# A change to a kernel

A Trainium2 kernel in Tile for eight cores. Each change is traced through the code before it is run; then its result is given, and at the end why.

## The inputs

From the reference program:

~~~python
kernel_name = 'mk_perceiver_d1_seqx_r4_af3934'
~~~

The reference program's inputs, by name, type and shape, before any split over the cores:

~~~text
x: bfloat16 [1, 128, 256]
ctx_1024: bfloat16 [1, 12544, 256]
L0_xattn_Wqkv: bfloat16 [768, 256]
L0_xattn_Wout: bfloat16 [256, 256]
L0_xattn_b_out: bfloat16 [256]
L0_xattn_Wgate: bfloat16 [256, 256]
L0_xattn_b_gate: bfloat16 [256]
L0_xattn_gamma: bfloat16 [256]
L0_xattn_beta: bfloat16 [256]
L0_attn_wq: bfloat16 [256, 256]
L0_attn_wk: bfloat16 [256, 256]
L0_attn_wv: bfloat16 [256, 256]
L0_attn_wo: bfloat16 [256, 256]
L0_attn_gq: bfloat16 [256]
L0_attn_gk: bfloat16 [256]
L0_attn_gv: bfloat16 [256]
L0_attn_go: bfloat16 [256]
L0_ffn_w1: bfloat16 [1024, 256]
L0_ffn_b1: bfloat16 [1024]
L0_ffn_w2: bfloat16 [256, 1024]
L0_ffn_b2: bfloat16 [256]
~~~

## The kernel

This version passes the check below. Lines that stand in the diff are not repeated here, as marked.

~~~python
import math
import numpy as np
import ml_dtypes
import concourse.bass as bass
import concourse.tile as tile
from concourse import mybir
BF = mybir.dt.bfloat16
F16 = mybir.dt.float16
F32 = mybir.dt.float32
A = mybir.AluOpType
F = mybir.ActivationFunctionType
AX = mybir.AxisListType
G8 = [list(range(8))]
NK = 1568
# ... lines 15 to 62 stand in the diff
    V, S, P, PE = nc.vector, nc.scalar, nc.gpsimd, nc.tensor
    pid = nc.sync.partition_id()
    with (
        tc.sbuf_pool(name="cst", bufs=1) as cp,
        tc.sbuf_pool(name="wrk", bufs=2) as wp,
        tc.psum_pool(name="ps", bufs=1) as pp,
    ):
        ctr = [0]
        def ct(shape, dt, name):
            return cp.tile(shape, dt, name=name)
        def bank():
            ctr[0] += 1
            return pp.tile([128, 512], F32, name=f"bk{ctr[0]}", tag="bk", bufs=3)
        def spair():
# ... lines 77 to 137 stand in the diff
        P.memset(ones1[:], 1.0)
        onesf = ct([128, 128], F32, "onesf")
        P.memset(onesf[:], 1.0)
        def rsqrt(out, in_, n):
            P.tensor_tensor(out=out, in0=in_, in1=nhalf[:, :n][:in_.shape[0]], op=A.pow)
# ... lines 143 to 206 stand in the diff
        s127 = ct([128, 4], F32, "s127")
        w1T = ct([128, 2, 8, 128], BF, "w1T")
        w2T = ct([128, 8, 256], BF, "w2T")
        def prep_out():
            pt = bank()[:].bitcast(BF)
            for c2 in range(2):
                for o2 in range(2):
                    transp(pt[:, c2 * 256 + o2 * 128:][:, :128], wout[:, o2, c2 * 128:(c2 + 1) * 128])
                    transp(pt[:, 512 + c2 * 256 + o2 * 128:][:, :128], wgate[:, o2, c2 * 128:(c2 + 1) * 128])
            V.tensor_scalar(woT[:, :, 0:256], pt[:, 0:512].rearrange("p (a b) -> p a b", a=2), 0.5, None, op0=A.mult)
            wgT = ct([128, 2, 256], BF, "wgT")
            V.tensor_copy(wgT[:].rearrange("p a b -> p (a b)"), pt[:, 512:1024])
            pg = bank()
            for c2 in range(2):
                for o2 in range(2):
                    PE.matmul(pg[:, c2 * 256:(c2 + 1) * 256], lhsT=wout[:, o2, c2 * 128:(c2 + 1) * 128], rhs=wgT[:, o2], start=(o2 == 0), stop=(o2 == 1))
            V.tensor_copy(woT[:, :, 256:512], pg[:].rearrange("p (a b) -> p a b", a=2))
            pb = bank()
            for o2 in range(2):
                PE.matmul(pb[0:1, 0:256], lhsT=boutc[:, o2:o2 + 1], rhs=wgT[:, o2], start=(o2 == 0), stop=(o2 == 1))
            V.tensor_scalar(brow[:, 0:256], bout[:], 0.5, None, op0=A.mult)
            V.tensor_tensor(out=brow[:, 256:512], in0=pb[0:1, 0:256], in1=bgate[:], op=A.add)
        invs = ct([128, 4], F32, "invs")
        def prep_scale():
            asum = ct([128, 4], F32, "asum")
            V.tensor_reduce(asum[:], w4[:].rearrange("p m t c -> p m (t c)"), axis=AX.X, op=A.add, apply_absolute_value=True)
            pb = bank()
            PE.matmul(pb[:, 0:4], lhsT=onesf[:], rhs=asum[:], start=True, stop=True)
            sw = ct([128, 4], F32, "sw")
            V.tensor_scalar(sw[:], pb[:, 0:4], 1.0 / 65536.0, 1e-5, op0=A.mult, op1=A.max)
            V.reciprocal(invs[:], sw[:])
            V.tensor_scalar(s127[:], sw[:], 1.0 / 127.0, None, op0=A.mult)
            V.tensor_scalar(s127[:, 0:1], s127[:, 0:1], 0.25, None, op0=A.mult)
        def prep_tern(m):
            t1 = wp.tile([128, 512], F16, name="tq1")
            P.tensor_scalar(t1[:], w4[:, m].rearrange("p t c -> p (t c)"), invs[:, m:m + 1], MAGIC, op0=A.mult, op1=A.add)
            t2 = wp.tile([128, 512], F16, name="tq2")
            V.tensor_scalar(t2[:], t1[:], MAGIC + 1.0, MAGIC - 1.0, op0=A.min, op1=A.max)
            t3 = wp.tile([128, 512], BF, name="tq3")
            V.tensor_scalar(t3[:], t2[:], MAGIC, None, op0=A.subtract)
            pt = bank()[:].bitcast(BF)
            for c2 in range(2):
                for o2 in range(2):
                    transp(pt[:, c2 * 256 + o2 * 128:][:, :128], t3[:, o2 * 256 + c2 * 128:][:, :128])
            V.tensor_copy(w4T[:, m].rearrange("p a b -> p (a b)"), pt[:, 0:512])
        al1 = ct([128, 8], F32, "al1")
        al2 = ct([128, 2], F32, "al2")
        bw1 = ct([128, 8, 256], BF, "bw1")
        bw2 = ct([128, 2, 1024], BF, "bw2")
        def prep_f1(hf):
            sl = slice(4 * hf, 4 * hf + 4)
            V.tensor_reduce(al1[:, sl], w1[:, sl], axis=AX.X, op=A.add, apply_absolute_value=True)
            S.activation(bw1[:, sl], w1[:, sl], F.Sign)
            V.tensor_scalar(al1[:, sl], al1[:, sl], 1.0 / 256.0, None, op0=A.mult)
            for t in range(4 * hf, 4 * hf + 4):
                V.tensor_scalar(bw1[:, t], bw1[:, t], al1[:, t:t + 1], None, op0=A.mult)
            for c2 in range(2):
                pt = bank()[:].bitcast(BF)
                for t in range(4):
                    transp(pt[:, t * 128:(t + 1) * 128], bw1[:, 4 * hf + t, c2 * 128:(c2 + 1) * 128])
                V.tensor_copy(w1T[:, c2, sl].rearrange("p a b -> p (a b)"), pt[:, 0:512])
        def prep_f2(d2):
            V.tensor_reduce(al2[:, d2:d2 + 1], w2[:, d2], axis=AX.X, op=A.add, apply_absolute_value=True)
            S.activation(bw2[:, d2], w2[:, d2], F.Sign)
            V.tensor_scalar(bw2[:, d2], bw2[:, d2], al2[:, d2:d2 + 1], 1.0 / 1024.0, op0=A.mult, op1=A.mult)
            pt = bank()[:].bitcast(BF)
# ... lines 273 to 365 stand in the diff
        with tc.collective(replica_groups=G8, shared_outs=[every[:]], sems=1) as cc:
            (recv,) = cc.sems
            inc = cc.remote_dma_broadcast_einops(every[:], mine[:], remote_sem=recv, repeat="R p f -> S p R f")
# ... lines 369 to 375 stand in the diff
        att = ct([128, 16, 16], BF, "att")
        V.tensor_tensor(out=att[:], in0=oh[:, :, 0:16], in1=rl[:].unsqueeze(2).broadcast_to([128, 16, 16]), op=A.mult)
        attf = att[:].rearrange("p h d -> p (h d)")
        pt = bank()[:].bitcast(BF)
        for c2 in range(2):
            transp(pt[:, c2 * 128:(c2 + 1) * 128], attf[:, c2 * 128:(c2 + 1) * 128])
        attT = ct([128, 2, 128], BF, "attT")
        V.tensor_copy(attT[:].rearrange("p a b -> p (a b)"), pt[:, 0:256])
        po = bank()
        PE.matmul(po[:], lhsT=ones1[:], rhs=brow[:], start=True, stop=False)
        for c2 in range(2):
            PE.matmul(po[:], lhsT=attT[:, c2], rhs=woT[:, c2], start=False, stop=(c2 == 1))
        th = ct([128, 256], F32, "th")
        S.activation(th[:], po[:, 256:512], F.Tanh, scale=0.5)
        dd = ct([128, 256], F32, "dd")
        V.tensor_tensor(out=dd[:], in0=po[:, 0:256], in1=resh[:], op=A.subtract)
        uu = ct([128, 256], F32, "uu")
        V.tensor_tensor(out=uu[:], in0=po[:, 0:256], in1=xres[:], op=A.add)
        x1 = ct([128, 256], F32, "x1")
        V.tensor_tensor(out=dd[:], in0=dd[:], in1=th[:], op=A.mult)
        V.tensor_tensor(out=x1[:], in0=dd[:], in1=uu[:], op=A.add)
        mv1 = ct([128, 2], F32, "mv1")
        stats(mv1[:], x1[:])
        v1 = ct([128, 1], F32, "v1")
        V.tensor_scalar(v1[:], mv1[:, 1:2], 1.0 + 1e-6, 1e-11, op0=A.mult, op1=A.add)
        r1 = ct([128, 1], F32, "r1")
        rsqrt(r1[:], v1[:], 1)
        def quant(xg, am, s, s127w, n, name):
            t = ct([128, n], F32, name + "t")
            V.tensor_scalar(t[:], am, s, 1e-5, op0=A.mult, op1=A.max)
            rc = ct([128, n], F32, name + "rc")
            V.reciprocal(rc[:], t[:])
            ef = ct([128, n], F32, name + "ef")
            V.tensor_scalar(ef[:], rc[:], s, 127.0, op0=A.mult, op1=A.mult)
            iv = ct([128, n], F32, name + "iv")
            V.tensor_tensor(out=iv[:], in0=t[:], in1=s127w, op=A.mult)
            y16 = ct([128, n, 256], F16, name + "y16")
            yq = ct([128, n, 256], BF, name + "yq")
            for m in range(n):
                V.tensor_scalar(y16[:, m], xg[:, m], ef[:, m:m + 1], MAGIC, op0=A.mult, op1=A.add)
                V.tensor_scalar(yq[:, m], y16[:, m], MAGIC, iv[:, m:m + 1], op0=A.subtract, op1=A.mult)
            return yq
        xg = ct([128, 3, 256], F32, "xg")
        am = ct([128, 3], F32, "am")
        for m in range(3):
            V.scalar_tensor_tensor(xg[:, m], in0=x1[:], scalar=mv1[:, 0:1], in1=gqkvo[:, m], op0=A.subtract, op1=A.mult)
            V.tensor_reduce(am[:, m:m + 1], xg[:, m], axis=AX.X, op=A.max, apply_absolute_value=True)
        yq = quant(xg, am[:], r1[:], s127[:, 0:3], 3, "q3")
        pt = bank()[:].bitcast(BF)
        for m in range(3):
            for c2 in range(2):
                transp(pt[:, (m * 2 + c2) * 128:][:, :128], yq[:, m, c2 * 128:(c2 + 1) * 128])
        yT = ct([128, 3, 2, 128], BF, "yT")
        for m in range(3):
            (V.tensor_copy if m != 1 else S.copy)(yT[:, m].rearrange("p a b -> p (a b)"), pt[:, m * 256:(m + 1) * 256])
        pq, pk, pv = bank(), bank(), bank()
        for o2 in range(2):
            for c2 in range(2):
                PE.matmul(pq[:, o2 * 128:(o2 + 1) * 128], lhsT=w4T[:, 0, c2, o2 * 128:(o2 + 1) * 128], rhs=yT[:, 0, c2], start=(c2 == 0), stop=(c2 == 1))
                PE.matmul(pk[:, o2 * 128:(o2 + 1) * 128], lhsT=w4T[:, 1, c2, o2 * 128:(o2 + 1) * 128], rhs=yT[:, 1, c2], start=(c2 == 0), stop=(c2 == 1))
        for c2 in range(2):
            PE.matmul(pv[:, 0:256], lhsT=yT[:, 2, c2], rhs=w4T[:, 2, c2], start=(c2 == 0), stop=(c2 == 1))
        qTm = ct([128, 2, 2, 128], BF, "qTm")
        kTs = ct([128, 2, 128], BF, "kTs")
        V.tensor_scalar(qTm[:, :, 0], pq[:, 0:256].rearrange("p (j q) -> p j q", j=2), pm[:, 0:1], None, op0=A.mult)
        S.activation(qTm[:, :, 1], pq[:, 0:256].rearrange("p (j q) -> p j q", j=2), F.Copy, scale=pm[:, 1:2])
        S.copy(kTs[:].rearrange("p j q -> p (j q)"), pk[:, 0:256])
        V2 = ct([128, 16, 17], BF, "V2")
        P.memset(V2[:, :, 16:17], 1.0)
        V.tensor_copy(V2[:, :, 0:16], pv[:, 0:256].rearrange("p (h d) -> p h d", d=16))
        O2 = pp.tile([128, 272], F32, name="O2", tag="O", bufs=1)
        first = True
# ... lines 448 to 454 stand in the diff
                    PE.matmul(sp[:, b, j * 256:(j + 1) * 256], lhsT=kTs[r0:r0 + 32, j], rhs=qTm[r0:r0 + 32, j].rearrange("p e q -> p (e q)"), start=False, stop=(j == 1))
            pb = wp.tile([128, 2, 512], BF, name="pb", bufs=4)
            S.activation(pb[:], sp[:], F.Exp)
            for b in range(2):
                for j in range(2):
                    for e in range(2):
                        h = 8 * j + 2 * (2 * ch + b) + e
                        PE.matmul(O2[:, h * 17:h * 17 + 17], lhsT=pb[:, b, (2 * j + e) * 128:][:, :128], rhs=V2[:, h], start=first, stop=(ch + b + j + e == 4))
                        first = False
        o2h = O2[:].rearrange("p (h d) -> p h d", d=17)
        rl2 = ct([128, 16], F32, "rl2")
        V.reciprocal(rl2[:], o2h[:, :, 16])
        yy = ct([128, 16, 16], F32, "yy")
        V.tensor_tensor(out=yy[:], in0=o2h[:, :, 0:16], in1=rl2[:].unsqueeze(2).broadcast_to([128, 16, 16]), op=A.mult)
        yyf = yy[:].rearrange("p h d -> p (h d)")
        ysq = ct([128, 256], F32, "ysq")
        ssq = ct([128, 1], F32, "ssq")
        S.activation(ysq[:], yyf, F.Square, accum_out=ssq[:])
        v2 = ct([128, 1], F32, "v2")
        V.tensor_scalar(v2[:], ssq[:], 1.0 / 256.0, 1e-6, op0=A.mult, op1=A.add)
        r2 = ct([128, 1], F32, "r2")
        rsqrt(r2[:], v2[:], 1)
        yg = ct([128, 1, 256], F32, "yg")
        am2 = ct([128, 1], F32, "am2")
        V.tensor_tensor(out=yg[:, 0], in0=yyf, in1=gqkvo[:, 3], op=A.mult)
        V.tensor_reduce(am2[:], yg[:, 0], axis=AX.X, op=A.max, apply_absolute_value=True)
        yo = quant(yg, am2[:], r2[:], s127[:, 3:4], 1, "q1")
        pt = bank()[:].bitcast(BF)
        for c2 in range(2):
            transp(pt[:, c2 * 128:(c2 + 1) * 128], yo[:, 0, c2 * 128:(c2 + 1) * 128])
        yoT = ct([128, 2, 128], BF, "yoT")
        V.tensor_copy(yoT[:].rearrange("p a b -> p (a b)"), pt[:, 0:256])
        pw = bank()
        for c2 in range(2):
            PE.matmul(pw[:, 0:256], lhsT=yoT[:, c2], rhs=w4T[:, 3, c2], start=(c2 == 0), stop=(c2 == 1))
        x2 = ct([128, 256], F32, "x2")
        V.tensor_tensor(out=x2[:], in0=pw[:, 0:256], in1=x1[:], op=A.add)
        mv2 = ct([128, 2], F32, "mv2")
        stats(mv2[:], x2[:])
        v3 = ct([128, 1], F32, "v3")
        V.tensor_scalar(v3[:], mv2[:, 1:2], 1e-5, None, op0=A.add)
        r3 = ct([128, 1], F32, "r3")
        rsqrt(r3[:], v3[:], 1)
        xf = ct([128, 256], BF, "xf")
        V.tensor_scalar(xf[:], x2[:], mv2[:, 0:1], r3[:], op0=A.subtract, op1=A.mult)
        pt = bank()[:].bitcast(BF)
        for c2 in range(2):
            transp(pt[:, c2 * 128:(c2 + 1) * 128], xf[:, c2 * 128:(c2 + 1) * 128])
        xfT = ct([128, 2, 128], BF, "xfT")
        V.tensor_copy(xfT[:].rearrange("p a b -> p (a b)"), pt[:, 0:256])
        hp = spair()
        hT = ct([128, 8, 128], BF, "hT")
        for b in range(2):
            PE.matmul(hp[:, b], lhsT=b1[:], rhs=sel[:, b * 512:(b + 1) * 512], start=True, stop=False)
            for t in range(4):
                for c2 in range(2):
                    PE.matmul(hp[:, b, t * 128:(t + 1) * 128], lhsT=w1T[:, c2, 4 * b + t], rhs=xfT[:, c2], start=False, stop=(t == 3 and c2 == 1))
            S.activation(hT[:, 4 * b:4 * b + 4].rearrange("p a b -> p (a b)"), hp[:, b], F.Gelu)
        pf = bank()
        PE.matmul(pf[:, 0:256], lhsT=ones1[:], rhs=b2[:], start=True, stop=False)
        for t in range(8):
            PE.matmul(pf[:, 0:256], lhsT=hT[:, t], rhs=w2T[:, t], start=False, stop=(t == 7))
        ob = ct([128, 256], BF, "ob")
        V.tensor_tensor(out=ob[:], in0=pf[:, 0:256], in1=x2[:], op=A.add)
        nc.sync.dma_start(out=outs[0][0], in_=ob[:])
~~~

## The check

Each version is built for the chip and then run in the instruction-level simulator with its race detector on. The run must end, and the outputs must be finite and agree with the reference within bounds. A version can fail by a data race, a semaphore race, a deadlock, NaN or inf, wrong values, a read of memory that it has not written, or a refusal by the build. The simulator fills memory that was never written with NaN and refuses most reads of bytes that still belong to an earlier tile. Tile gives a tile its slot at its first write; tiles of one tag take their slots in the order in which the code first writes them, while other ready work may be reordered; a deadlock over slots is found when the kernel is built.

## Change 1, to the kernel above

~~~diff
--- before.py
+++ after.py
@@ -15,48 +15,57 @@
 NT = 12
 MAGIC = 1536.0
 def input_shard_spec():
-    return {"ctx_1024": (None, ("core_a", "core_b", "hbm"), None)}
+    return {}
 def _tables():
+    b = ml_dtypes.bfloat16
     inv = 1.0 / 10000.0 ** (np.arange(0, 16, 2) / 16.0)
-    loc = np.concatenate([(np.arange(128)[None, :] * NT + np.arange(NT)[:, None]).reshape(-1), np.arange(NT * 128, NK)])
-    rope = np.zeros((8, 128, NK), np.float32)
+    p = np.arange(128)
+    loc = np.stack([(t // 6) * 768 + p * 6 + t % 6 for t in range(NT)], 1)
+    loct = np.arange(NT * 128, NK)
+    def cs(k):
+        ang = k[..., None] * inv
+        c, s = np.cos(ang), np.sin(ang)
+        return np.concatenate([s, s, c, c], -1)
+    def hat(k, nb):
+        pos = (k + 0.5) / 98.0 - 0.5
+        j0 = np.floor(pos)
+        n0 = (j0 + 1).astype(int) - nb
+        h = np.zeros(k.shape + (16,))
+        np.put_along_axis(h, n0[..., None], (1.0 - (pos - j0))[..., None], -1)
+        np.put_along_axis(h, n0[..., None] + 1, (pos - j0)[..., None], -1)
+        return h
+    pf = p.astype(np.float32)
+    d = np.abs(pf[None, :] - pf[:, None])
+    b128 = np.exp(-d * 0.1) - d * 0.05
+    core = np.zeros((8, 128, 448))
     for c in range(8):
-        ang = (NK * c + loc)[None, :] * inv[:, None]
-        cs, sn = np.cos(ang), np.sin(ang)
-        rope[c] = np.tile(np.concatenate([cs, cs, sn, sn]), (4, 1))
-    pos = (loc + 0.5) / 98.0 - 0.5
-    j0 = np.floor(pos)
-    fr = pos - j0
-    n0 = (j0 + 1).astype(int)
-    wt = np.zeros((32, NK), np.float32)
-    wt[n0, np.arange(NK)] = 1.0 - fr
-    wt[n0 + 1, np.arange(NK)] = fr
-    wt = np.tile(wt, (4, 1))
-    p = np.arange(128, dtype=np.float32)
-    d = np.abs(p[None, :] - p[:, None])
-    b128 = np.exp(-d * 0.1) - d * 0.05
-    bias = np.zeros((8, 32, 512), np.float32)
-    for c in range(8):
-        idx = np.clip(16 * c - 1 + np.arange(18), 0, 127)
-        bias[c, :18] = np.tile(b128[idx], (1, 4))
-    bias = np.tile(bias[:, None], (1, 4, 1, 1)).reshape(8 * 128, 512)
-    angq = np.arange(128)[:, None] * inv[None, :]
+        core[c, :, 0:384] = cs(NK * c + loc).reshape(128, 384)
+        core[c, 0:32, 384:416] = cs(NK * c + loct)
+        for g in range(2):
+            idx = np.clip(16 * c - 1 + 8 * g + np.arange(16), 0, 127)
+            core[c, :, 416 + 16 * g:432 + 16 * g] = b128[idx].T
+    cst = np.zeros((128, C_END), np.uint16)
+    def put(o, v):
+        v = np.ascontiguousarray(v).view(np.uint16)
+        cst[:v.shape[0], o:o + v.shape[1]] = v
+    put(C_IDB, np.eye(128).astype(b))
+    put(C_IDH, np.eye(128).astype(np.float16))
+    angq = p[:, None] * inv[None, :]
     cq, sq = np.cos(angq) * 0.25, np.sin(angq) * 0.25
-    ropeq = np.concatenate([cq, cq, -sq, sq], 1).astype(np.float32)
-    k = np.arange(128)
-    cm = np.where(k[:, None] > k[None, :], -30000.0, 0.0).astype(np.float32)
-    cm = np.tile(cm, (1, 4))
+    put(C_RQ, np.concatenate([cq, cq, -sq, sq], 1).astype(np.float32))
+    h12 = np.stack([hat(loc[:, t], 8 * (t // 6)) for t in range(NT)], 1)
+    put(C_HAT, h12.reshape(128, 192).astype(np.float16))
+    put(C_HTT, hat(loct, 8).astype(np.float16))
     pm = np.zeros((128, 2), np.float32)
-    pm[(k // 16) % 2 == 0, 0] = 1.0
-    pm[(k // 16) % 2 == 1, 1] = 1.0
+    pm[(p // 16) % 2 == 0, 0] = 1.0
+    pm[(p // 16) % 2 == 1, 1] = 1.0
+    put(C_PM, pm)
+    put(C_CM, np.where(p[:, None] > p[None, :], -30000.0, 0.0).astype(b))
     sel = np.zeros((8, 8, 128), np.float32)
     for i in range(8):
         sel[i, i] = 1.0
-    b = ml_dtypes.bfloat16
-    return dict(
-        rope=rope.reshape(1024, NK).astype(np.float16), wt=wt.astype(np.float16),
-        bias=bias.astype(np.float16), ropeq=ropeq, cm=cm.astype(b),
-        ident=np.eye(128, dtype=np.float32).astype(b), pm=pm, sel=sel.reshape(8, 1024).astype(b))
+    return dict(core=core.reshape(1024, 448).astype(np.float16), cst=cst, sel=sel.reshape(8, 1024).astype(b))
+C_IDB, C_IDH, C_RQ, C_HAT, C_HTT, C_PM, C_CM, C_END = 0, 128, 256, 320, 512, 528, 532, 660
 def kernel(tc, ins, outs):
     nc = tc.nc
     T = {k: nc.inline_tensor(v, name="tab_" + k) for k, v in _tables().items()}
@@ -77,61 +86,63 @@
             ctr[0] += 1
             return pp.tile([128, 2, 512], F32, name=f"sp{ctr[0]}", tag="sp", bufs=2)
         ctx = ins["ctx_1024"][0]
+        x_sb = ct([128, 256], BF, "x_sb")
+        cst = ct([128, C_END], mybir.dt.uint16, "cst")
+        wqkv = ct([128, 6, 256], BF, "wqkv")
         cx = ct([128, NT, 256], BF, "cx")
         cxt = ct([32, 256], BF, "cxt")
-        cmain = ctx[0:NT * 128, :].rearrange("(p t) c -> p t c", t=NT)
-        x_sb = ct([128, 256], BF, "x_sb")
-        wqkv = ct([128, 6, 256], BF, "wqkv")
-        ident = ct([128, 128], BF, "ident")
-        rope = ct([128, NK], F16, "rope")
-        wt = ct([128, NK], F16, "wt")
-        bias = ct([128, 512], F16, "bias")
-        ropeq = ct([128, 32], F32, "ropeq")
-        gam = ct([128, 2], BF, "gam")
-        bet = ct([128, 2], BF, "bet")
+        core = ct([128, 448], F16, "core")
+        gb = ct([128, 2, 2], BF, "gb")
+        w4 = ct([128, 4, 2, 256], BF, "w4")
+        wout = ct([128, 2, 256], BF, "wout")
+        wgate = ct([128, 2, 256], BF, "wgate")
+        w1 = ct([128, 8, 256], BF, "w1")
+        w2 = ct([128, 2, 1024], BF, "w2")
+        b1 = ct([8, 128], BF, "b1")
+        b2 = ct([1, 256], BF, "b2")
+        bout = ct([1, 256], BF, "bout")
+        boutc = ct([128, 2], BF, "boutc")
+        bgate = ct([1, 256], BF, "bgate")
+        gqkvo = ct([128, 4, 256], BF, "gqkvo")
+        sel = ct([8, 1024], BF, "sel")
+        ident = cst[:, C_IDB:C_IDB + 128].bitcast(BF)
+        identh = cst[:, C_IDH:C_IDH + 128].bitcast(F16)
+        ropeq = cst[:, C_RQ:C_RQ + 64].bitcast(F32)
+        hat = cst[:, C_HAT:C_HAT + 192].bitcast(F16).rearrange("p (t n) -> p t n", n=16)
+        hatt = cst[0:32, C_HTT:C_HTT + 16].bitcast(F16)
+        pm = cst[:, C_PM:C_PM + 4].bitcast(F32)
+        cm = cst[:, C_CM:C_CM + 128].bitcast(BF)
+        cs = core[:, 0:384].rearrange("p (t s d) -> p t s d", s=2, d=16)
+        cst_t = core[0:32, 384:416].rearrange("p (s d) -> p s d", s=2)
+        bq = core[:, 416:448].rearrange("p (g n) -> p g n", g=2)
+        gam, bet = gb[:, 0], gb[:, 1]
+        def cload(eng, t0, n):
+            g, o = t0 // 6, t0 % 6
+            eng.dma_start(out=cx[:, t0:t0 + n], in_=ctx[bass.ds(pid * NK + 768 * g, 768), :].rearrange("(p t) c -> p t c", t=6)[:, o:o + n])
         nc.scalar.dma_start(out=x_sb[:], in_=ins["x"][0])
-        nc.sync.dma_start(out=cx[:, 0:2], in_=cmain[:, 0:2])
+        nc.scalar.dma_start(out=cst[:], in_=T["cst"][:, :])
         nc.scalar.dma_start(out=wqkv[:], in_=ins["L0_xattn_Wqkv"][:, :].rearrange("(t p) c -> p t c", p=128))
-        nc.sync.dma_start(out=ident[:], in_=T["ident"][:, :])
-        nc.sync.dma_start(out=gam[:], in_=ins["L0_xattn_gamma"][:].rearrange("(t p) -> p t", p=128))
-        nc.sync.dma_start(out=bet[:], in_=ins["L0_xattn_beta"][:].rearrange("(t p) -> p t", p=128))
-        nc.scalar.dma_start(out=ropeq[:], in_=T["ropeq"][:, :])
-        nc.sync.dma_start(out=rope[:], in_=T["rope"][bass.ds(pid * 128, 128), :])
-        nc.sync.dma_start(out=bias[:], in_=T["bias"][bass.ds(pid * 128, 128), :])
-        nc.scalar.dma_start(out=wt[:], in_=T["wt"][:, :])
-        nc.sync.dma_start(out=cx[:, 2:6], in_=cmain[:, 2:6])
-        nc.scalar.dma_start(out=cx[:, 6:12], in_=cmain[:, 6:12])
-        nc.scalar.dma_start(out=cxt[:], in_=ctx[NT * 128:NK, :])
-        cm = ct([128, 512], BF, "cm")
-        nc.sync.dma_start(out=cm[:], in_=T["cm"][:, :])
-        pm = ct([128, 2], F32, "pm")
-        nc.sync.dma_start(out=pm[:], in_=T["pm"][:, :])
-        sel = ct([8, 1024], BF, "sel")
-        nc.sync.dma_start(out=sel[:], in_=T["sel"][:, :])
-        w4 = ct([128, 4, 2, 256], BF, "w4")
+        cload(nc.sync, 0, 2)
+        nc.sync.dma_start(out=gb[:, 0], in_=ins["L0_xattn_gamma"][:].rearrange("(t p) -> p t", p=128))
+        nc.sync.dma_start(out=gb[:, 1], in_=ins["L0_xattn_beta"][:].rearrange("(t p) -> p t", p=128))
+        nc.sync.dma_start(out=core[:], in_=T["core"][bass.ds(pid * 128, 128), :])
+        cload(nc.sync, 2, 4)
+        cload(nc.sync, 6, 6)
+        nc.sync.dma_start(out=cxt[:], in_=ctx[bass.ds(pid * NK + NT * 128, 32), :])
+        nc.sync.dma_start(out=wout[:], in_=ins["L0_xattn_Wout"][:, :].rearrange("(t p) c -> p t c", p=128))
+        nc.sync.dma_start(out=wgate[:], in_=ins["L0_xattn_Wgate"][:, :].rearrange("(t p) c -> p t c", p=128))
+        nc.sync.dma_start(out=boutc[:], in_=ins["L0_xattn_b_out"][:].rearrange("(t p) -> p t", p=128))
+        nc.sync.dma_start(out=bout[:], in_=ins["L0_xattn_b_out"][:].rearrange("(o p) -> o p", o=1))
+        nc.sync.dma_start(out=bgate[:], in_=ins["L0_xattn_b_gate"][:].rearrange("(o p) -> o p", o=1))
         for m, n in enumerate(("wq", "wk", "wv", "wo")):
             nc.sync.dma_start(out=w4[:, m], in_=ins["L0_attn_" + n][:, :].rearrange("(t p) c -> p t c", p=128))
-        wout = ct([128, 2, 256], BF, "wout")
-        wgate = ct([128, 2, 256], BF, "wgate")
-        nc.scalar.dma_start(out=wout[:], in_=ins["L0_xattn_Wout"][:, :].rearrange("(t p) c -> p t c", p=128))
-        nc.scalar.dma_start(out=wgate[:], in_=ins["L0_xattn_Wgate"][:, :].rearrange("(t p) c -> p t c", p=128))
-        w1 = ct([128, 8, 256], BF, "w1")
-        w2 = ct([128, 2, 1024], BF, "w2")
-        nc.scalar.dma_start(out=w1[:], in_=ins["L0_ffn_w1"][:, :].rearrange("(t p) c -> p t c", p=128))
-        nc.scalar.dma_start(out=w2[:], in_=ins["L0_ffn_w2"][:, :].rearrange("(t p) c -> p t c", p=128))
-        b1 = ct([8, 128], BF, "b1")
-        nc.sync.dma_start(out=b1[:], in_=ins["L0_ffn_b1"][:].rearrange("(t p) -> t p", p=128))
-        b2 = ct([1, 256], BF, "b2")
-        nc.sync.dma_start(out=b2[:], in_=ins["L0_ffn_b2"][:].rearrange("(o p) -> o p", o=1))
-        bout = ct([1, 256], BF, "bout")
-        nc.sync.dma_start(out=bout[:], in_=ins["L0_xattn_b_out"][:].rearrange("(o p) -> o p", o=1))
-        boutc = ct([128, 2], BF, "boutc")
-        nc.sync.dma_start(out=boutc[:], in_=ins["L0_xattn_b_out"][:].rearrange("(t p) -> p t", p=128))
-        bgate = ct([1, 256], BF, "bgate")
-        nc.sync.dma_start(out=bgate[:], in_=ins["L0_xattn_b_gate"][:].rearrange("(o p) -> o p", o=1))
-        gqkvo = ct([128, 4, 256], BF, "gqkvo")
+        nc.sync.dma_start(out=w1[:], in_=ins["L0_ffn_w1"][:, :].rearrange("(t p) c -> p t c", p=128))
+        nc.sync.dma_start(out=w2[:], in_=ins["L0_ffn_w2"][:, :].rearrange("(t p) c -> p t c", p=128))
         for m, n in enumerate(("gq", "gk", "gv", "go")):
             nc.sync.dma_start(out=gqkvo[:, m], in_=ins["L0_attn_" + n][:].rearrange("(o p) -> o p", o=1).broadcast_to([128, 256]))
+        nc.sync.dma_start(out=sel[:], in_=T["sel"][:, :])
+        nc.sync.dma_start(out=b1[:], in_=ins["L0_ffn_b1"][:].rearrange("(t p) -> t p", p=128))
+        nc.sync.dma_start(out=b2[:], in_=ins["L0_ffn_b2"][:].rearrange("(o p) -> o p", o=1))
         nhalf = ct([128, 4], F32, "nhalf")
         P.memset(nhalf[:], -0.5)
         ones1 = ct([1, 128], BF, "ones1")
@@ -143,64 +154,6 @@
         def transp(out, in_):
             k = in_.shape[0]
             PE.transpose(out, in_, ident[:k, :k])
-        wkT = ct([128, 2, 16, 32], BF, "wkT")
-        wvT = ct([128, 2, 256], BF, "wvT")
-        wqT = ct([128, 2, 256], BF, "wqT")
-        for c2 in range(2):
-            pt = bank()[:].bitcast(BF)
-            for m in range(6):
-                transp(pt[:, m * 128:(m + 1) * 128], wqkv[:, m, c2 * 128:(c2 + 1) * 128])
-            kt = pt[:, 256:512].rearrange("p (h d) -> p h d", d=16)
-            S.copy(wqT[:, c2], pt[:, 0:256])
-            V.tensor_copy(wkT[:, c2, :, 0:16], kt)
-            V.tensor_scalar(wkT[:, c2, :, 16:24], kt[:, :, 8:16], -1.0, None, op0=A.mult)
-            V.tensor_copy(wkT[:, c2, :, 24:32], kt[:, :, 0:8])
-            S.copy(wvT[:, c2], pt[:, 512:768])
-        def stats(dst, src, np_=128):
-            st = wp.tile([128, 6], F32, name="st", bufs=6)
-            V.bn_stats(st[:np_], src)
-            V.bn_aggr(dst, st[:np_])
-        mvx = ct([128, 2], F32, "mvx")
-        stats(mvx[:], x_sb[:])
-        vv = ct([128, 2], F32, "vv")
-        V.tensor_scalar(vv[:, 0:1], mvx[:, 1:2], 1.0 + 1e-5, 1e-10, op0=A.mult, op1=A.add)
-        V.tensor_scalar(vv[:, 1:2], mvx[:, 1:2], 1e-5, None, op0=A.add)
-        rx = ct([128, 2], F32, "rx")
-        rsqrt(rx[:], vv[:], 2)
-        xq = ct([128, 256], BF, "xq")
-        V.tensor_scalar(xq[:], x_sb[:], mvx[:, 0:1], rx[:, 0:1], op0=A.subtract, op1=A.mult)
-        rxh = ct([128, 1], F32, "rxh")
-        V.tensor_scalar(rxh[:], rx[:, 1:2], 0.5, None, op0=A.mult)
-        resh = ct([128, 256], F32, "resh")
-        V.tensor_scalar(resh[:], x_sb[:], mvx[:, 0:1], rxh[:], op0=A.subtract, op1=A.mult)
-        xres = ct([128, 256], F32, "xres")
-        V.tensor_tensor(out=xres[:], in0=x_sb[:], in1=resh[:], op=A.add)
-        pt = bank()[:].bitcast(BF)
-        xqT = ct([128, 2, 128], BF, "xqT")
-        for c2 in range(2):
-            transp(pt[:, c2 * 128:(c2 + 1) * 128], xq[:, c2 * 128:(c2 + 1) * 128])
-        for c2 in range(2):
-            V.tensor_scalar(xqT[:, c2], pt[:, c2 * 128:(c2 + 1) * 128], gam[:, c2:c2 + 1], bet[:, c2:c2 + 1], op0=A.mult, op1=A.add)
-        qp = bank()
-        for c2 in range(2):
-            PE.matmul(qp[:, 0:256], lhsT=xqT[:, c2], rhs=wqT[:, c2], start=(c2 == 0), stop=(c2 == 1))
-        qh = qp[:, 0:256].rearrange("p (h d) -> p h d", d=16)
-        ra = ct([128, 16, 16], F32, "ra")
-        rb = ct([128, 16, 16], F32, "rb")
-        cosq = ropeq[:, 0:16].unsqueeze(1).broadcast_to([128, 16, 16])
-        snq = ropeq[:, 16:24].unsqueeze(1).broadcast_to([128, 16, 8])
-        spq = ropeq[:, 24:32].unsqueeze(1).broadcast_to([128, 16, 8])
-        V.tensor_tensor(out=ra[:], in0=qh, in1=cosq, op=A.mult)
-        V.tensor_tensor(out=rb[:, :, 0:8], in0=qh[:, :, 8:16], in1=snq, op=A.mult)
-        V.tensor_tensor(out=rb[:, :, 8:16], in0=qh[:, :, 0:8], in1=spq, op=A.mult)
-        qd = ct([128, 16, 32], BF, "qd")
-        V.tensor_tensor(out=qd[:, :, 0:16], in0=ra[:], in1=rb[:], op=A.add)
-        V.tensor_tensor(out=qd[:, :, 16:32], in0=ra[:], in1=rb[:], op=A.add)
-        pt = bank()[:].bitcast(BF)
-        for g in range(4):
-            transp(pt[:, g * 128:(g + 1) * 128], qd[:, 4 * g:4 * g + 4].rearrange("p h d -> p (h d)"))
-        QT = ct([128, 4, 128], BF, "QT")
-        S.copy(QT[:].rearrange("p g q -> p (g q)"), pt[:, 0:512])
         woT = ct([128, 2, 512], BF, "woT")
         brow = ct([1, 512], BF, "brow")
         w4T = ct([128, 4, 2, 256], BF, "w4T")
@@ -273,93 +226,238 @@
             for t in range(8):
                 transp(pt[:, t * 128:(t + 1) * 128], bw2[:, d2, t * 128:(t + 1) * 128])
             V.tensor_copy(w2T[:, :, d2 * 128:(d2 + 1) * 128], pt[:].rearrange("p (a b) -> p a b", a=8))
+        def prep_q():
+            V.tensor_tensor(out=qd[:, 1, :, 0:16], in0=ra[:], in1=rb[:], op=A.add)
+            mkqt(1)
+            V.tensor_scalar(rxh[:], rx[:, 1:2], 0.5, None, op0=A.mult)
+            V.tensor_scalar(resh[:], x_sb[:], mvx[:, 0:1], rxh[:], op0=A.subtract, op1=A.mult)
+            P.tensor_tensor(out=xres[:], in0=x_sb[:], in1=resh[:], op=A.add)
         prep = [prep_out, prep_scale, lambda: prep_tern(0), lambda: prep_tern(1), lambda: prep_tern(2), lambda: prep_tern(3),
                 lambda: prep_f1(0), lambda: prep_f1(1), lambda: prep_f2(0), lambda: prep_f2(1)]
+        def transph(out, in_):
+            k = in_.shape[0]
+            PE.transpose(out, in_, identh[:k, :k])
+        def stats(dst, src, np_=128):
+            st = wp.tile([128, 6], F32, name="st", bufs=6)
+            V.bn_stats(st[:np_], src)
+            V.bn_aggr(dst, st[:np_])
+        kd = ct([128, NT, 16, 32], F16, "kd")
+        kdt = ct([32, 16, 32], F16, "kdt")
+        wkv = ct([128, 2, 768], BF, "wkv")
+        wqT = ct([128, 2, 256], BF, "wqT")
+        qd = ct([128, 2, 16, 32], F16, "qd")
+        QT = ct([128, 2, 4, 128], F16, "QT")
         O = pp.tile([128, 272], F32, name="O", tag="O", bufs=1)
-        def front(tl, n, xin):
-            mv = wp.tile([128, 2, 2], F32, name="mv", bufs=3)
-            for j in range(tl):
-                stats(mv[:n, j], xin(j), n)
-            va = wp.tile([128, 2], F32, name="va", bufs=3)
-            V.tensor_scalar(va[:n, :tl], mv[:n, :tl, 1], 1e-5, None, op0=A.add)
-            rr = wp.tile([128, 2], F32, name="rr", bufs=3)
-            rsqrt(rr[:n, :tl], va[:n, :tl], tl)
-            nm = wp.tile([128, 2], F32, name="nm", bufs=3)
-            V.scalar_tensor_tensor(nm[:n, :tl], in0=mv[:n, :tl, 0], scalar=-1.0, in1=rr[:n, :tl], op0=A.mult, op1=A.mult)
-            xn = wp.tile([128, 2, 256], BF, name="xn", bufs=3)
-            for j in range(tl):
-                P.tensor_scalar(xn[:n, j], xin(j), rr[:n, j:j + 1], nm[:n, j:j + 1], op0=A.mult, op1=A.add)
-            pt = bank()[:].bitcast(BF)
-            for c2 in range(2):
-                for j in range(tl):
-                    transp(pt[:, c2 * 256 + j * n:][:, :n], xn[:n, j, c2 * 128:(c2 + 1) * 128])
-            xT = wp.tile([128, 2, 256], BF, name="xT", bufs=3)
-            for c2 in range(2):
-                V.tensor_scalar(xT[:, c2, :tl * n], pt[:, c2 * 256:][:, :tl * n], gam[:, c2:c2 + 1], bet[:, c2:c2 + 1], op0=A.mult, op1=A.add)
-            return xT
-        def kproj(xT, nk, col):
-            KT = wp.tile([128, 4, 256], BF, name="KT", bufs=3)
-            for j in range(2):
-                kp = bank()
-                for g in (2 * j, 2 * j + 1):
+        mvs, rrs, nms, xns, pts, xTs, KTs, VVs, kps, pbs = {}, {}, {}, {}, {}, {}, {}, {}, {}, {}
+        def nkeys(t):
+            return 32 if t == NT else 128
+        def tiles_of(u):
+            return [NT] if u == 6 else [2 * u, 2 * u + 1]
+        def xin(t):
+            return cxt[:] if t == NT else cx[:, t]
+        def st_stats(t):
+            u, n = t // 2, nkeys(t)
+            if t % 2 == 0:
+                mvs[u] = wp.tile([128, 2, 2], F32, name="mv", bufs=4)
+            stats(mvs[u][:n, t % 2], xin(t), n)
+            if t % 2 == 1 or t == NT:
+                w = len(tiles_of(u))
+                va = wp.tile([128, 2], F32, name="va", bufs=4)
+                V.tensor_scalar(va[:n, :w], mvs[u][:n, :w, 1], 1e-5, None, op0=A.add)
+                rrs[u] = wp.tile([128, 2], F32, name="rr", bufs=4)
+                rsqrt(rrs[u][:n, :w], va[:n, :w], w)
+        def st_nm(u):
+            n, w = nkeys(2 * u), len(tiles_of(u))
+            nms[u] = wp.tile([128, 2], F32, name="nm", bufs=4)
+            V.scalar_tensor_tensor(nms[u][:n, :w], in0=mvs[u][:n, :w, 0], scalar=-1.0, in1=rrs[u][:n, :w], op0=A.mult, op1=A.mult)
+        def st_norm(u, eng):
+            n = nkeys(2 * u)
+            xns[u] = wp.tile([128, 2, 256], BF, name="xn", bufs=3)
+            for j, t in enumerate(tiles_of(u)):
+                if eng is V:
+                    V.tensor_scalar(xns[u][:n, j], xin(t), mvs[u][:n, j, 0:1], rrs[u][:n, j:j + 1], op0=A.subtract, op1=A.mult)
+                else:
+                    P.tensor_scalar(xns[u][:n, j], xin(t), rrs[u][:n, j:j + 1], nms[u][:n, j:j + 1], op0=A.mult, op1=A.add)
+        def st_lnt(u):
+            n = nkeys(2 * u)
+            pts[u] = bank()[:].bitcast(BF)
+            for c2 in range(2):
+                for j in range(len(tiles_of(u))):
+                    transp(pts[u][:, c2 * 256 + j * n:][:, :n], xns[u][:n, j, c2 * 128:(c2 + 1) * 128])
+        def st_xT(u):
+            w = nkeys(2 * u) * len(tiles_of(u))
+            xTs[u] = wp.tile([128, 2, 256], BF, name="xT", bufs=3)
+            for c2 in range(2):
+                V.tensor_scalar(xTs[u][:, c2, :w], pts[u][:, c2 * 256:][:, :w], gamf[:, c2:c2 + 1], betf[:, c2:c2 + 1], op0=A.mult, op1=A.add)
+        def st_k(t):
+            u, j, n = t // 2, t % 2, nkeys(t)
+            kp = kps[t] = bank()
+            for c2 in range(2):
+                PE.matmul(kp[:n, :], lhsT=xTs[u][:, c2, j * 128:j * 128 + n], rhs=wkv[:, c2, 0:512], start=(c2 == 0), stop=(c2 == 1))
+        def st_rope(t):
+            n = nkeys(t)
+            pr = wp.tile([128, 2, 16, 16], F16, name="pr", bufs=3)
+            tab = (cst_t if t == NT else cs[:, t]).unsqueeze(2).broadcast_to([n, 2, 16, 16])
+            V.tensor_tensor(out=pr[:n], in0=kps[t][:n, :].rearrange("p (s h d) -> p s h d", s=2, d=16), in1=tab, op=A.mult)
+            dst = kdt[:, :, 0:16] if t == NT else kd[:, t, :, 0:16]
+            (V if t < 2 else P).tensor_tensor(out=dst, in0=pr[:n, 0], in1=pr[:n, 1], op=A.add)
+        def st_v(t):
+            u, j = t // 2, t % 2
+            vp = bank()
+            if t == NT:
+                for g in range(4):
                     for c2 in range(2):
-                        PE.matmul(kp[:, (g % 2) * nk:][:, :nk], lhsT=wkT[:, c2, 4 * g:4 * g + 4].rearrange("p h d -> p (h d)"), rhs=xT[:, c2, :nk], start=(c2 == 0), stop=(c2 == 1))
-                V.tensor_tensor(out=KT[:, 2 * j:2 * j + 2, :nk], in0=kp[:, 0:2 * nk].rearrange("p (g k) -> p g k", g=2),
-                                in1=rope[:, col:col + nk].unsqueeze(1).broadcast_to([128, 2, nk]), op=A.mult)
-            return KT
-        for pr in range(6):
-            xT = front(2, 128, lambda j: cx[:, 2 * pr + j])
-            KT = kproj(xT, 256, pr * 256)
-            vp = bank()
-            for j in range(2):
-                for c2 in range(2):
-                    PE.matmul(vp[:, j * 256:(j + 1) * 256], lhsT=xT[:, c2, j * 128:(j + 1) * 128], rhs=wvT[:, c2], start=(c2 == 0), stop=(c2 == 1))
-            VV = wp.tile([128, 2, 16, 17], BF, name="VV", bufs=3)
-            P.memset(VV[:, :, :, 16:17], 1.0)
-            V.tensor_copy(VV[:, :, :, 0:16], vp[:].rearrange("p (j h d) -> p j h d", j=2, d=16))
-            for j in range(2):
-                col = (2 * pr + j) * 128
-                for ch in range(2):
-                    sp = spair()
+                        PE.matmul(vp[32 * g:32 * g + 32, 0:64], lhsT=xTs[u][:, c2, 0:32], rhs=wkv[:, c2, 512 + 64 * g:576 + 64 * g], start=(c2 == 0), stop=(c2 == 1))
+                for g in range(4):
+                    S.copy(VT[32 * g:32 * g + 32, 4 * g:4 * g + 4, 0:16], vp[32 * g:32 * g + 32, 0:64].rearrange("p (h d) -> p h d", d=16))
+                return
+            for c2 in range(2):
+                PE.matmul(vp[:, 0:256], lhsT=xTs[u][:, c2, j * 128:(j + 1) * 128], rhs=wkv[:, c2, 512:768], start=(c2 == 0), stop=(c2 == 1))
+            S.copy(VV[:, t % 4, :, 0:16], vp[:, 0:256].rearrange("p (h d) -> p h d", d=16))
+        def st_kt(t):
+            n = nkeys(t)
+            pt = bank()[:].bitcast(F16)
+            src = kdt if t == NT else kd[:, t]
+            for g in range(4):
+                transph(pt[:, g * n:(g + 1) * n], src[:, 4 * g:4 * g + 4].rearrange("p h d -> p (h d)"))
+            KTs[t] = wp.tile([128, 4, 128], F16, name="KT", bufs=3)
+            V.tensor_copy(KTs[t][:, :, 0:n], pt[:, 0:4 * n].rearrange("p (g k) -> p g k", g=4))
+        def st_s(t):
+            gi = min(t // 6, 1)
+            pbs[t] = []
+            for ch in range(2):
+                sp = spair()
+                for g in range(4):
                     for b in range(2):
                         r0 = 32 * (2 * ch + b)
-                        PE.matmul(sp[:, b], lhsT=wt[r0:r0 + 32, col:col + 128], rhs=bias[r0:r0 + 32, :], start=True, stop=False)
-                    for g in range(4):
-                        for b in range(2):
-                            r0 = 32 * (2 * ch + b)
-                            PE.matmul(sp[:, b, g * 128:(g + 1) * 128], lhsT=KT[r0:r0 + 32, g, j * 128:(j + 1) * 128], rhs=QT[r0:r0 + 32, g, :], start=False, stop=(g == 3))
-                    pb = wp.tile([128, 2, 512], BF, name="pb", bufs=4)
-                    S.activation(pb[:], sp[:], F.Exp)
-                    for g in range(4):
-                        for b in range(2):
-                            h = 4 * g + 2 * ch + b
-                            PE.matmul(O[:, h * 17:h * 17 + 17], lhsT=pb[:, b, g * 128:(g + 1) * 128], rhs=VV[:, j, h, :], start=(pr + j + ch + g + b == 0), stop=False)
-            for _ in range(2):
-                if prep:
-                    prep.pop(0)()
-        xT = front(1, 32, lambda j: cxt[:])
-        KT = kproj(xT, 32, NT * 128)
-        vp = bank()
-        for g in range(4):
-            for c2 in range(2):
-                PE.matmul(vp[32 * g:32 * g + 32, 0:64], lhsT=xT[:, c2, 0:32], rhs=wvT[:, c2, 64 * g:64 * g + 64], start=(c2 == 0), stop=(c2 == 1))
+                        if t == NT:
+                            PE.matmul(sp[32 * g:32 * g + 32, b, 0:128], lhsT=KTs[t][r0:r0 + 32, g, 0:32], rhs=QT[r0:r0 + 32, gi, g, :], start=True, stop=True, tile_position=(r0, 32 * g))
+                        else:
+                            PE.matmul(sp[:, b, g * 128:(g + 1) * 128], lhsT=KTs[t][r0:r0 + 32, g, :], rhs=QT[r0:r0 + 32, gi, g, :], start=(g == 0), stop=(g == 3))
+                pb = wp.tile([128, 2, 512], BF, name="pb", bufs=4)
+                w = 128 if t == NT else 512
+                S.activation(pb[:, :, 0:w], sp[:, :, 0:w], F.Exp)
+                pbs[t].append(pb)
+        def st_pv(t):
+            for ch in range(2):
+                pb = pbs[t][ch]
+                if t == NT:
+                    for b in range(2):
+                        i = 2 * ch + b
+                        PE.matmul(O[:].rearrange("p (g i d) -> p g i d", g=4, i=4)[:, :, i], lhsT=pb[:, b, 0:128], rhs=VT[:].rearrange("p (g i) d -> p g i d", i=4)[:, :, i], start=False, stop=(i == 3))
+                    continue
+                for g in range(4):
+                    for b in range(2):
+                        h = 4 * g + 2 * ch + b
+                        PE.matmul(O[:, h * 17:h * 17 + 17], lhsT=pb[:, b, g * 128:(g + 1) * 128], rhs=VV[:, t % 4, h, :], start=(t + ch + g + b == 0), stop=False)
+        VV = ct([128, 4, 16, 17], BF, "VV")
         VT = ct([128, 16, 17], BF, "VT")
+        dmy = ct([1, 2], F32, "dmy")
+        gamf = ct([128, 2], F32, "gamf")
+        betf = ct([128, 2], F32, "betf")
+        S.activation(dmy[:, 0:1], nhalf[0:1, 0:1], F.Exp)
+        P.memset(VV[:, :, :, 16:17], 1.0)
         P.memset(VT[:], 0.0)
         for g in range(4):
             P.memset(VT[32 * g:32 * g + 32, 4 * g:4 * g + 4, 16:17], 1.0)
-            V.tensor_copy(VT[32 * g:32 * g + 32, 4 * g:4 * g + 4, 0:16], vp[32 * g:32 * g + 32, 0:64].rearrange("p (h d) -> p h d", d=16))
-        for ch in range(2):
-            sp = spair()
-            for g in range(4):
-                for b in range(2):
-                    r0 = 32 * (2 * ch + b)
-                    PE.matmul(sp[32 * g:32 * g + 32, b, 0:128], lhsT=wt[r0:r0 + 32, NT * 128:NK], rhs=bias[r0:r0 + 32, 0:128], start=True, stop=False, tile_position=(r0, 32 * g))
-                    PE.matmul(sp[32 * g:32 * g + 32, b, 0:128], lhsT=KT[r0:r0 + 32, g, 0:32], rhs=QT[r0:r0 + 32, g, :], start=False, stop=True, tile_position=(r0, 32 * g))
-            pb = wp.tile([128, 2, 128], BF, name="pbt", bufs=2)
-            S.activation(pb[:], sp[:, :, 0:128], F.Exp)
-            for b in range(2):
-                i = 2 * ch + b
-                PE.matmul(O[:].rearrange("p (g i d) -> p g i d", g=4, i=4)[:, :, i], lhsT=pb[:, b], rhs=VT[:].rearrange("p (g i) d -> p g i d", i=4)[:, :, i], start=False, stop=(i == 3))
+        mvx = ct([128, 2], F32, "mvx")
+        vv = ct([128, 2], F32, "vv")
+        rx = ct([128, 2], F32, "rx")
+        rxh = ct([128, 1], F32, "rxh")
+        xq = ct([128, 256], BF, "xq")
+        resh = ct([128, 256], F32, "resh")
+        xres = ct([128, 256], F32, "xres")
+        xqT = ct([128, 2, 128], BF, "xqT")
+        stats(mvx[:], x_sb[:])
+        V.tensor_scalar(vv[:, 0:1], mvx[:, 1:2], 1.0 + 1e-5, 1e-10, op0=A.mult, op1=A.add)
+        V.tensor_scalar(vv[:, 1:2], mvx[:, 1:2], 1e-5, None, op0=A.add)
+        rsqrt(rx[:], vv[:], 2)
+        st_stats(0)
+        st_stats(1)
+        V.tensor_scalar(xq[:], x_sb[:], mvx[:, 0:1], rx[:, 0:1], op0=A.subtract, op1=A.mult)
+        V.tensor_copy(gamf[:], gam)
+        V.tensor_copy(betf[:], bet)
+        ptq = bank()[:].bitcast(BF)
+        for c2 in range(2):
+            transp(ptq[:, c2 * 128:(c2 + 1) * 128], xq[:, c2 * 128:(c2 + 1) * 128])
+        for c2 in range(2):
+            V.tensor_scalar(xqT[:, c2], ptq[:, c2 * 128:(c2 + 1) * 128], gamf[:, c2:c2 + 1], betf[:, c2:c2 + 1], op0=A.mult, op1=A.add)
+        for t in (0, 1):
+            P.tensor_copy(kd[:, t, :, 16:32], hat[:, t].unsqueeze(1).broadcast_to([128, 16, 16]))
+        st_norm(0, V)
+        for c2 in range(2):
+            pt = bank()[:].bitcast(BF)
+            for m in range(6):
+                transp(pt[:, m * 128:(m + 1) * 128], wqkv[:, m, c2 * 128:(c2 + 1) * 128])
+            kt = pt[:, 256:512].rearrange("p (h d) -> p h d", d=16)
+            k2 = wkv[:, c2, 0:256].rearrange("p (h d) -> p h d", d=16)
+            S.copy(wqT[:, c2], pt[:, 0:256])
+            V.tensor_copy(wkv[:, c2, 256:768], pt[:, 256:768])
+            S.activation(k2[:, :, 0:8], kt[:, :, 8:16], F.Copy, scale=-1.0)
+            S.copy(k2[:, :, 8:16], kt[:, :, 0:8])
+        st_lnt(0)
+        st_xT(0)
+        qp = bank()
+        for c2 in range(2):
+            PE.matmul(qp[:, 0:256], lhsT=xqT[:, c2], rhs=wqT[:, c2], start=(c2 == 0), stop=(c2 == 1))
+        st_k(0)
+        qh = qp[:, 0:256].rearrange("p (h d) -> p h d", d=16)
+        ra = ct([128, 16, 16], F32, "ra")
+        rb = ct([128, 16, 16], F32, "rb")
+        V.tensor_tensor(out=ra[:], in0=qh, in1=ropeq[:, 0:16].unsqueeze(1).broadcast_to([128, 16, 16]), op=A.mult)
+        V.tensor_tensor(out=rb[:, :, 0:8], in0=qh[:, :, 8:16], in1=ropeq[:, 16:24].unsqueeze(1).broadcast_to([128, 16, 8]), op=A.mult)
+        V.tensor_tensor(out=rb[:, :, 8:16], in0=qh[:, :, 0:8], in1=ropeq[:, 24:32].unsqueeze(1).broadcast_to([128, 16, 8]), op=A.mult)
+        st_rope(0)
+        for g in range(2):
+            P.tensor_copy(qd[:, g, :, 16:32], bq[:, g].unsqueeze(1).broadcast_to([128, 16, 16]))
+        V.tensor_tensor(out=qd[:, 0, :, 0:16], in0=ra[:], in1=rb[:], op=A.add)
+        st_k(1)
+        st_v(0)
+        st_kt(0)
+        st_v(1)
+        def mkqt(g):
+            pt = bank()[:].bitcast(F16)
+            for i in range(4):
+                transph(pt[:, i * 128:(i + 1) * 128], qd[:, g, 4 * i:4 * i + 4].rearrange("p h d -> p (h d)"))
+            (V.tensor_copy if g else S.copy)(QT[:, g].rearrange("p g q -> p (g q)"), pt[:, 0:512])
+        mkqt(0)
+        st_rope(1)
+        st_stats(2)
+        st_stats(3)
+        st_nm(1)
+        st_norm(1, V)
+        st_lnt(1)
+        st_xT(1)
+        for t in range(2, NT):
+            P.tensor_copy(kd[:, t, :, 16:32], hat[:, t].unsqueeze(1).broadcast_to([128, 16, 16]))
+            if t == 3:
+                st_stats(4)
+                st_stats(5)
+        P.tensor_copy(kdt[:, :, 16:32], hatt.unsqueeze(1).broadcast_to([32, 16, 16]))
+        fill = [prep_q] + prep
+        for t in range(NT + 2):
+            if t % 2 == 0 and 2 <= t // 2 + 1 <= 6:
+                st_xT(t // 2 + 1)
+            if t <= NT:
+                st_s(t)
+            if t >= 1:
+                st_pv(t - 1)
+            if t % 2 == 0 and 2 <= t // 2 + 2 <= 6:
+                st_nm(t // 2 + 2)
+                st_norm(t // 2 + 2, P)
+            if t + 1 <= NT:
+                st_kt(t + 1)
+            if t + 2 <= NT:
+                st_k(t + 2)
+                st_rope(t + 2)
+                st_v(t + 2)
+            if t % 2 == 1 and 2 <= (t + 3) // 2 <= 6:
+                st_lnt((t + 3) // 2)
+            if t + 6 <= NT:
+                st_stats(t + 6)
+            for _ in range(2 if t % 2 else 1):
+                if fill:
+                    fill.pop(0)()
         mine = ct([128, 272], BF, "mine")
         V.tensor_copy(mine[:], O[:])
         every = ct([128, 8, 272], BF, "every")
@@ -369,7 +467,7 @@
             cc.wait_inc(recv, inc, acquire=[every[:]])
         os_ = bank()
         for r in range(8):
-            PE.matmul(os_[:, 0:272], lhsT=ident[:], rhs=every[:, r], start=(r == 0), stop=(r == 7))
+            PE.matmul(os_[:, 0:272], lhsT=ident, rhs=every[:, r], start=(r == 0), stop=(r == 7))
         oh = os_[:, 0:272].rearrange("p (h d) -> p h d", d=17)
         rl = ct([128, 16], F32, "rl")
         V.reciprocal(rl[:], oh[:, :, 16])
@@ -448,7 +546,7 @@
         for ch in range(2):
             sp = spair()
             for b in range(2):
-                PE.matmul(sp[:, b], lhsT=ident[:], rhs=cm[:], start=True, stop=False)
+                PE.matmul(sp[:, b], lhsT=ident, rhs=cm.unsqueeze(1).broadcast_to([128, 4, 128]), start=True, stop=False)
             for j in range(2):
                 for b in range(2):
                     r0 = 32 * (2 * ch + b)
~~~

### Trace

1. Hunks in order.
- Shard spec becomes `{}`. Tables become `core` [1024,448] f16, `cst` [128,660] u16 and `sel`.
- Loads: packed `cst` with bitcast views; `gb`, `core`; `cload` slices full `ctx` by `pid`; most loads move to the sync queue.
- Old weight and query preparation is removed here and rebuilt lower down.
- `prep_q` is added. K becomes key-major with rope, plus 16 bias dimensions in f16. Stage functions use tags `st, mv, va, rr, nm, xn, xT, pr, KT, pb, bk, sp`. `VV` becomes a fixed 4-slot tile.
- `ident` and `cm` become access patterns; `cm` is broadcast as a matmul operand.

2. Table offsets. IDB 0–128, IDH 128–256, RQ 256–320 (32 fp32), HAT 320–512 (12·16), HTT 512–528, PM 528–532, CM 532–660. RQ starts at byte 512 and PM at byte 1056, both multiples of 4. `put` fills only 32 rows for HTT, and `hatt` reads `cst[0:32]`. The remainder is zeros and the whole array is loaded, so no byte is unwritten.

3. Do keys match tables? `loc[:, t] = (t//6)*768 + p*6 + t%6`. `cload(0,2)`, `(2,4)`, `(6,6)` give g=0 o=0, g=0 o=2, g=1 o=0, with row 768g+6p+o. They agree. The tail starts at 1536 in both. Core 7 ends at 8·1568 = 12544, consistent with an unsharded context. `pid` comes from `nc.sync`, and every load using it is on sync.

4. Does the hat fit 16 columns? For g=0, k=767: pos=7.33, n0=8, n0+1=9. For g=1, k=768: pos=7.34, n0=8−8=0. For k=1567: pos=15.49, n0=8, next 9. Bias row index is `16*c-1+8*g+n`, so the −8 and +8 cancel. The tail uses `gi=min(12//6,1)=1` and `hat(loct, 8)`: agreement.

5. Rope. `wkv` 0:256 holds (−k[8:16], k[0:8]), 256:512 holds k, 512:768 holds v. The table is `[s,s,c,c]`, so s=0 multiplies the rotated part by sin and s=1 the plain part by cos. The sum is the usual rotation. `pr` is [n,2,16,16]; the table view [n,2,16] is unsqueezed at 2. One PSUM input and one SBUF input: legal, with three free dimensions. The following add on P touches only SBUF.

6. Score dimensions: `kd` and `qd` are 32 wide per head, four heads give 128, and `transph` of [128,128] goes into f16 PSUM with an f16 identity. 4·128 f16 is 1 KiB, within a bank. The tail writes `pt[:, g*32:(g+1)*32]` from [32,128], and `KT[:, :, 0:32]` is what `st_s(12)` reads.

7. PSUM flags in `st_s`. For ch, bank b always uses r0=32(2ch+b). g=0 has start and clears the bank's bits; g=1..3 without start overwrite other columns because their bits are clear. The Trainium skill's PSUM page states that rule. Could two row tiles meet in one bank? b=0 and b=1 are different banks, so no. In the tail each g writes its own quadrant with start, row tile fixed per bank; Exp reads columns 0:128 only, all 128 partitions written.

8. O: the start condition `t+ch+g+b == 0` holds only for the first matmul. The tail accumulates with start=False onto written columns. The last stop is at i=3. `VT` is zeroed, ones are put in column 16 per quadrant, V values by S.copy in the same quadrants.

9. Order of the stages. t=0: s(0), nm/norm(2) using stats 4,5 written earlier; kt(1), k(2), v(2) with xT(1). t=1: kt(2), k(3), lnt(2). t=2: xT(2) first, then norm(3) from stats 6,7, and k(4). t=6: stats(12); t=8: norm(6); t=9: lnt(6); t=10: xT(6), k(12), rope(12), v(12); t=11: kt(12); t=12: s(12), pv(11); t=13: pv(12). Every producer precedes its consumer. `QT[:,1]` is written by `prep_q` at t=0, before t=6 uses it.

10. Can slots deadlock? `pb` has 4: s(t) allocates two while pbs[t−1] holds two, released by pv(t−1) before s(t+1). `sp` has 2, each freed by its Exp. `bk` has 3. Before the loop, kps[1] lives across v(0), kt(0), v(1), mkqt(0), each freed by a copy that stands earlier than the next need; qp and kps[0] are read by then. In odd trips pts[u] lives through the fills until xT, leaving two; `prep_out` takes pt, pg, pb, but pt is read before pb is written. `mv`, `rr`, `xn`, `xT`, `KT` each keep at most two or three generations within their bufs. `nm` of u=1 is written but never read, which holds no reader back.

11. `VV` slot reuse: at trip t, v(t+2) overwrites slot (t−2)%4, whose last reader pv(t−2) was in trip t−1. Tile tracks this on one tile. Column 16 is never overwritten by `0:16`.

12. PSUM budget: sp 2·2 + bk 3 + O 1 = 8 banks. SBUF: `kd` adds 12288 B, `rope` and `wt` remove 6272 B; other growth is small.

13. Operand legality. Are mixed types paired? K and V projections are bf16·bf16, scores f16·f16, PV bf16·bf16. Scalars gamf, betf, rr, mv are fp32. P never reads PSUM: its inputs, `cx`, `pr`, `hat`, `bq` and `resh` among them, are all in SBUF. Partition starts of paired SBUF inputs are all 0 in the elementwise operations, and equal (`r0`) in the score matmuls.

14. `cm.unsqueeze(1).broadcast_to([128,4,128])` goes against output `sp[:, b]` [128,512]: 512 elements each, same tiled order as the old table, stride-0 moving read. The Trainium skill does not say whether differing ranks are refused. The hardware reads patterns, so this is legal there. The bitcast of a sliced view is likewise a builder matter; the printed lines give whole-element multiples.

15. Names: `ra`, `rb`, `mkqt` are used in `prep_q`, called only in the loop after their definition. `ident` is used as an access pattern in `os_`, `transp` and the mask matmul. `resh` and `xres` are written at t=0, well before `dd` and `uu`.

16. Weighing: no ordering, slot or value fault is found. The riskiest accesses are the rank-3 mask operand, which holds the same 512 elements as `sp[:, b]`, and the reuse of `VV`, closed by pv(t−2) preceding v(t+2). The forecast is a pass, with the remaining risk in a builder refusal.

Verdict before the run: it passes the check (chance of passing: 80 in 100).

### Result

The version passed the check.

## Why change 1 passed

A near version produced NaN or inf:

~~~text
concourse.bass_interp.WorkerFailure: Worker process crashed during simulation: 1 (exit code 1), 2 (exit code 1), 3 (exit code 1), 5 (exit code 1), 6 (exit code 1), 7 (exit code 1), 8 (exit code 1)
Worker 1 raised bass_rust.NonfiniteError: tab_cst has 214 nan elements, 0.2533143939393939%
(The other workers' errors are in this exception's `raised`, and on stderr.)
~~~

From that version to this one:

~~~diff
--- before.py
+++ after.py
@@ -65,5 +65,5 @@
     for i in range(8):
         sel[i, i] = 1.0
-    return dict(core=core.reshape(1024, 448).astype(np.float16), cst=cst.view(np.float16), sel=sel.reshape(8, 1024).astype(b))
+    return dict(core=core.reshape(1024, 448).astype(np.float16), cst=cst, sel=sel.reshape(8, 1024).astype(b))
 C_IDB, C_IDH, C_RQ, C_HAT, C_HTT, C_PM, C_CM, C_END = 0, 128, 256, 320, 512, 528, 532, 660
 def kernel(tc, ins, outs):
@@ -88,5 +88,5 @@
         ctx = ins["ctx_1024"][0]
         x_sb = ct([128, 256], BF, "x_sb")
-        cst = ct([128, C_END], F16, "cst")
+        cst = ct([128, C_END], mybir.dt.uint16, "cst")
         wqkv = ct([128, 6, 256], BF, "wqkv")
         cx = ct([128, NT, 256], BF, "cx")
@@ -107,8 +107,8 @@
         sel = ct([8, 1024], BF, "sel")
         ident = cst[:, C_IDB:C_IDB + 128].bitcast(BF)
-        identh = cst[:, C_IDH:C_IDH + 128]
+        identh = cst[:, C_IDH:C_IDH + 128].bitcast(F16)
         ropeq = cst[:, C_RQ:C_RQ + 64].bitcast(F32)
-        hat = cst[:, C_HAT:C_HAT + 192].rearrange("p (t n) -> p t n", n=16)
-        hatt = cst[0:32, C_HTT:C_HTT + 16]
+        hat = cst[:, C_HAT:C_HAT + 192].bitcast(F16).rearrange("p (t n) -> p t n", n=16)
+        hatt = cst[0:32, C_HTT:C_HTT + 16].bitcast(F16)
         pm = cst[:, C_PM:C_PM + 4].bitcast(F32)
         cm = cst[:, C_CM:C_CM + 128].bitcast(BF)
~~~

The easiest place to break was the packed table. `put` stores bit patterns of bf16, f16 and fp32 side by side in one array, so the dtype of the view through which they are read decides which halves count as NaN.

The passing lines are `cst=cst` (a uint16 array) and `ct([128, C_END], mybir.dt.uint16, "cst")`. A uint16 has no NaN. Each consumer then bitcasts only its own columns, such as `identh` to F16 and `ropeq` to F32.

The near version used `cst.view(np.float16)` and an F16 tile. The message names `tab_cst` with 214 NaN elements: 214 of 128·660 = 84480 is the printed percentage. The deciding rule, from the message and the lines that differ, is that where the simulator tests an operand for NaN, it does so in the dtype of the view through which it is read; the load of `T["cst"][:, :]` has no bitcast, so there it is the table's own dtype, f16 in the near version. An f16 with all exponent bits set and a nonzero mantissa is NaN.

Likely the source is the low halves of the fp32 `ropeq` entries. The bf16 values 1.0 and -30000 and the high halves of `ropeq` read as finite f16.

The other risks close in code. `st_pv(t - 1)` precedes the reuse of its `VV` slot, and in the full tiles `start=(g == 0)` clears each score bank once; in the tail each `start=True` matmul clears only its own quadrant.

On a chip. No chip run of this version is shown, and a pass in the simulator leaves that open.

The trace in hindsight. The forecast was right. Steps 3, 4, 9, 10 and 11 decided it: key order, bias columns, stage order and slot counts all recount correctly. Step 2 checked offsets and that every byte is written, and step 14 left the bitcast as "a builder matter". Neither asked in which format the mixed table is checked for NaN, the risk the near version met. The run settles step 14's doubts: the broadcast `cm` operand and the bitcast slices were accepted. Step 14 rested on unknown builder behaviour and said so.

To carry over. When a change packs several dtypes into one constant table, check the dtype of each view through which the table is read, its load included: other formats' bits can read as NaN through a float view, while a load through an unsigned integer view, with each later view bitcast to the format of its own columns, does not meet them.
